# A change to a kernel

A Trainium2 kernel in raw Bass. Each change is traced through the code before it is run; then its result is given, and at the end why.

## The inputs

The reference program's inputs, by name, type and shape:

~~~text
L0_attn_x: float32 [4, 2048, 256]
L0_attn_w_qkv: float32 [768, 256]
L0_attn_w_out: float32 [256, 256]
L0_ffn_w_router: float32 [8, 256]
L0_ffn_w_gate: float32 [512, 256]
L0_ffn_w_down: float32 [8, 256, 512]
L0_c: float32 [4, 256]
L0_wmod: float32 [256, 1536]
~~~

## The kernel

This version passes the check below. Parts that the changes do not touch are left out, as marked.

~~~python
from contextlib import ExitStack
import concourse.bass as bass
from concourse import mybir
F32 = mybir.dt.float32
BF16 = mybir.dt.bfloat16
F32R = mybir.dt.float32r
I32 = mybir.dt.int32
ALU = mybir.AluOpType
ACT = mybir.ActivationFunctionType
AX_X = mybir.AxisListType.X
P = 128
D = 256
DC = D // P
H = 16
DH = D // H
HC = H // DC
VW = 32
CH = P // 2
SW = DH + 1
SPLIT = ((0, 0), (0, 1), (1, 0))
BATCH = 4
SEQ = 2048
TOK = BATCH * SEQ
TILES = TOK // P
GT = 4
GROUPS = TILES // GT
GW = GT * P
TPB = SEQ // P
GPB = TPB // GT
E = 8
F = 512
FC = F // P
CAP = 1280
SLOTS = E * CAP
ROW = D + 4 + D
BW = 256
BS = CAP // BW
EARLY = 8
RUN = (0, 1, 2)
PLACED = 6
BIG = 1.0e5
LN_EPS = 1e-5
DEN_EPS = 1e-6
NR = 28
def adaln_block(nc, x, wqkv, wo, wr, wg, wd, c, wmod, out, xe, mod_rows):
    with ExitStack() as ctx:
        def sb(name, shape, dt=F32):
            return ctx.enter_context(nc.sbuf_tensor(name, shape, dt))
        def ps(name):
            return ctx.enter_context(nc.psum_tensor(name, [P, 512], F32))
        def sem(name):
            return ctx.enter_context(nc.semaphore(name))
        X = sb("X", [P, TILES, D])
        QT = sb("QT", [P, 2, DC, GW])
        QM = sb("QM", [P, 2, 2, DC, P])
        KT = sb("KT", [P, 2, DC, GW])
        VA = sb("VA", [P, 2, GT, H, SW])
# ... lines 58 to 62 left out
        EX = sb("EX", [P, 2, GW])
# ... lines 64 to 67 left out
        AK = sb("AK", [P, 2 * D])
# ... lines 69 to 79 left out
        MB = sb("MB", [P, BATCH, 4, D])
# ... lines 81 to 83 left out
        before = sb("before", [P, P], BF16)
# ... lines 85 to 129 left out
        with ExitStack() as attention:
            Sm = attention.enter_context(nc.sbuf_tensor("Sm", [P, 2, H, P], F32))
        QS = sb("QS", [P, 2, FC, BW], F32R)
        KS = sb("KS", [P, 2, DC, BW], F32R)
        VS = sb("VS", [P, 2, DC, BW], F32R)
        w_d_lo = sb("w_d_lo", [P, FC, D], F32R)
        Smf = Sm[:].rearrange("p a h i -> p (a h i)")
        def Smh(tp):
            return Sm[:, tp].rearrange("p h i -> p (h i)")[:, 0:H * CH].rearrange("p (r m i) -> p r m i", r=4, i=CH)
# ... lines 139 to 156 left out
        WD = [[wq_flat[:, k * 1024:(k + 1) * 1024].rearrange("p (f n) -> p f n", f=FC) for k in range(2)],
# ... lines 158 to 160 left out
        XT = [a.rearrange("p (k c n) -> p k c n", k=2, c=DC)
# ... lines 162 to 166 left out
        PM = ctx.enter_context(nc.psum_tensor("PM", [P, 2, 512], F32))
        PJ, MD = [PJ0[:], PM[:, 0, :]], PM[:, 1, :]
        SCW = ctx.enter_context(nc.psum_tensor("SCW", [P, 4, 512], F32))
        SC = [SCW[:, k, :] for k in range(2)]
        KR, MA = SCW[:, 2, :], SCW[:, 3, :]
        OB = SCW[:, :, 2 * P:2 * P + DC * CH].rearrange("p (b k) (c i) -> p k b c i", k=2, c=DC)
        SB = ps("SB")
# ... lines 174 to 178 left out
        def pos_of(g):
            return last_pos if g == GROUPS - 1 else pos_pj if g == GROUPS - 2 else pos_sb
# ... lines 181 to 218 left out
        state_full = sem("state_full")
        state_read = sem("state_read")
        sbd_half = sem("sbd_half")
        sbd_done = sem("sbd_done")
# ... lines 223 to 230 left out
        x1_done = sem("x1_done")
# ... lines 232 to 244 left out
        lgt_full = sem("lgt_full")
        lgt_done = sem("lgt_done")
        lg_full = sem("lg_full")
        taken = sem("taken")
# ... lines 249 to 273 left out
        N_CONST = 13
        block = ctx.enter_context(nc.Block())
        def at_least(eng, s, n):
            if not (isinstance(n, int) and n <= 0):
                eng.wait_ge(s, n)
        def run_slots(slot, early=None):
            for n in range(-8, TILES + 10):
                slot(n // 8, n % 8, n)
                if early and n < 8:
                    early(n + 8)
        def tile_ok(n):
            return 0 <= n < TILES
        def routing(n):
            late = {TILES - 3: "pick", TILES - 2: "place", TILES - 1: "pick", TILES: "place"}
            if n in late:
                return GROUPS - 3 + (n - TILES + 3) // 2, late[n]
            return n // 4 - 2, ("columns", "first", "second", "place")[n % 4]
        def group_ok(n):
            return 0 <= n < GROUPS
        def head(cc, r, s):
            return cc * HC + 2 * r + s
        def lgt_of(g):
            return (PJ[1] if g == GROUPS - 2 else MD)[:, 0:P]
        def part(k):
            return slice(CH * k, CH * k + CH)
        @block.sync
        def _(sp):
            xg = x.rearrange("(g t p) d -> g p t d", t=GT, p=P)
            sp.dma_start(X[:, 0:GT, :], xg[0]).then_inc(x_in[0], 16)
            sp.wait_ge(x_in[0], 16)
            sp.dma_start(wmod_sb[:, :, 2 * D:6 * D], wmod[:, :, 2 * D:6 * D]).then_inc(wm_in[1], 16)
            sp.dma_start(X[:, GT:2 * GT, :], xg[1]).then_inc(x_in[1], 16)
            sp.wait_ge(wr_zero, 1)
            for dst, src in ((w_o[:], wo), (w_r[:, :, 0:E], wr), (w_g_raw, wg)):
                sp.dma_start(dst, src).then_inc(w_in, 16)
            def load_rows_of(g):
                sp.wait_ge(x_in[g % 2], g // 2 * 16)
                sp.dma_start(X[:, g * GT:(g + 1) * GT, :], xg[g]).then_inc(x_in[g % 2], 16)
            for g in range(2, 4):
                load_rows_of(g)
            sp.wait_ge(gate_fix, 5)
            sp.dma_start(mod_rows, mod12.rearrange("p k d -> p (k d)")).then_inc(mb_in, 16)
            sp.wait_ge(mb_in, 16)
            sp.dma_start(MB[:].rearrange("p b k d -> p b (k d)"),
# ... lines 318 to 320 left out
            def leave(g):
                k = g % 2
                sp.wait_ge(x1_done, g * GT + GT)
                sp.dma_start(out[g * GW:(g + 1) * GW, :].rearrange("(t p) d -> p t d", p=P),
                             X[:, g * GT:(g + 1) * GT, :]).then_inc(stored, 16)
                if g % GPB < 2:
                    at_least(sp, sent[k], g // 2 * 128)
                    sp.dma_start(Hrow[:, k, :, D + 4:ROW],
                                 MB[:, g // GPB, 3, :].unsqueeze(1).to_broadcast([P, GT, D])).then_inc(gb_in[k], 16)
            sp.wait_ge(w_lo, 1)
            sp.wait_ge(mb_in, 32)
            for g in range(GROUPS):
                leave(g)
                if group_ok(g + EARLY):
                    load_rows_of(g + EARLY)
            def load_wd(ep, k, n):
                if n >= 1:
                    sp.wait_ge(wd_hi, ep * 2 + k - 1)
                    sp.wait_ge(wd_lo, ep * 2 + k - 1)
                sp.dma_start(WD_raw[k].rearrange("p f n -> p (f n)"),
                             wd[bass.ds((ep * 2 + k) * P, P), :]).then_inc(wd_in[k], 16)
# ... lines 342 to 347 left out
            def load_rows(ep, s, n):
                S = ep * (2 * BS) + s
                if n >= BS:
                    sp.wait_ge(ys_done, 2 * (S - BS) + 2)
                sp.dma_start(Xr[s % BS],
                             xe[bass.ds(S * BW, BW), :].rearrange("(a p) r -> p a r", p=P)
                             ).then_inc(rows_in[s % BS], 16)
            def expert_pair(ep, n):
                for s in range(2 * BS):
                    if s % BS == 0 and not (n == 0 and s == 0):
                        load_wd(ep, s // BS, n)
                    load_rows(ep, s, 10 * n + s)
# ... lines 360 to 363 left out
        def _(pool):
# ... lines 365 to 396 left out
            def breather(k):
                pool.tensor_tensor(idle[:, k:k + 1], mhalf[:, 0:1], mhalf[:, 0:1], ALU.add).then_inc(breath, 1)
            def slot_(it, j, n):
                T = it * 8 + j
                G = it * 2 + j // 4
                gn, q, gp, tp = n // 4, j % 4, (j // 4) % 2, j % 2
                leaving = q < 2 and group_ok(gn - 3)
                def departure(g):
                    at_least(pool, rested, g)
                    pool.wait_ge(gb_in[g % 2], 16 * (g // GPB + 1))
                    pool.wait_ge(route, NR * g + NR)
                    pool.wait_ge(numbered, g + 1)
                    if g >= GROUPS - 2:
                        pool.wait_ge(rows_out, 2 * (g - GROUPS + 2) + 2)
                    pool.tensor_tensor(idle[:, 5:6], mhalf[:, 0:1], mhalf[:, 0:1], ALU.add).then_inc(rested, 1)
                    if g == 0:
                        pool.wait_ge(init_out, 16)
                if leaving and q == 0 and gn < GROUPS:
                    departure(gn - 3)
                def number(g):
                    pool.iota(Hrow[:, g % 2, :, D + 2:D + 3].rearrange("p t o -> p (t o)"), [[P, GT]], base=g * GW,
                              channel_multiplier=1, allow_small_or_imprecise_dtypes=True).then_inc(numbered, 1)
                def modulate():
# ... lines 420 to 423 left out
                    if gn >= 3 and q == 2:
                        pool.wait_ge(sent[hp], 128 * ((it - 1) if gp == 0 else it))
                    if q == 2:
                        number(gn - 1)
# ... lines 428 to 441 left out
                def send_row(t, k, par=1 - gp):
                    pool.indirect_dma_start(
                        xe, bass.IndirectOffsetOnAxis(sloti[:, par, k, t:t + 1], 0), Hrow[:, par, t, :], None,
                        bounds_check=last_slot, oob_is_err=False).then_inc(sent[par], 16)
                def low_part(cidx):
                    pool.wait_ge(h_hi, 2 * (G + 1) + cidx + 1)
                    pool.tensor_tensor(hT[:, 1, cidx, :], hT_raw[:, cidx, :], hT[:, 0, cidx, :].bitcast(F32),
                                       ALU.subtract).then_inc(h_lo, 1)
# ... lines 450 to 459 left out
                def last_deviations(t0, t1, part):
                    ts = slice(t0, t1)
                    pool.wait_ge(vpe2, GROUPS - 1 + part)
                    pool.tensor_tensor(rs2[:, ts], vp2[:, ts], mhalf[:, ts], ALU.pow).then_inc(pow2, 1)
                    pool.wait_ge(pow2, GROUPS - 1 + part)
                    pool.tensor_tensor(nb2[:, ts], nm2[:, ts], rs2[:, ts], ALU.mult).then_inc(rstd2, 1)
# ... lines 466 to 489 left out
                def deviations(rs, vp, nm, nb, s_vp, s_pow, s_rstd, count):
                    pool.wait_ge(s_vp, count)
                    pool.tensor_tensor(rs[:], vp[:], mhalf[:], ALU.pow).then_inc(s_pow, 1)
                    pool.wait_ge(s_pow, count)
                    pool.tensor_tensor(nb[:], nm[:], rs[:], ALU.mult).then_inc(s_rstd, 1)
# ... lines 495 to 528 left out
            def down_lo(ep, k):
                pool.wait_ge(wd_hi, ep * 2 + k + 1)
                pool.tensor_tensor(WD[k][1], WD_raw[k], WD[k][0].bitcast(F32), ALU.subtract).then_inc(wd_lo, 1)
            def give_back(ep, s, n):
                S = ep * (2 * BS) + s
# ... lines 534 to 557 left out
        def _(act):
# ... lines 559 to 579 left out
            def stage1_transposed(G, cidx):
                N = G + 1
                act.wait_ge(pj_full, 8 * N + cidx + 1)
                at_least(act, h_lo, 2 * (N - 1) + cidx + 1)
                b = N // 4
                act.activation(hT_raw[:, cidx, :], PJ[cidx][:], ACT.Identity, scale=saca[:, DC + cidx, b:b + 1],
                               bias=saca[:, cidx, b:b + 1]).then_inc(h_raw, 1)
            def stage1_hi(G, cidx):
                N = G + 1
                act.wait_ge(h_raw, 2 * N + cidx + 1)
                act.activation(hT[:, 0, cidx, :], hT_raw[:, cidx, :], ACT.Copy).then_inc(h_hi, 1)
            def stage1_qk(G, m, npar, n_next):
                N = G + 1
                act.wait_ge(pj_full, 8 * N + m + 3)
                if n_next >= 1 or m >= 2:
                    act.wait_ge(phi_done, 4 * N + m - 1)
                if n_next >= 2:
                    act.wait_ge(av_done, 4 * (N - 1))
                dst = KT if m < 2 else QT
                act.activation(EX[:, m % 2, :], PJ[m % 2][:], ACT.Exp)
                act.activation(dst[:, npar, m % 2, :], PJ[m % 2][:], ACT.Relu).then_inc(pj_read, 1)
            def normalise(dst, t, xt, rs, nb, s_ready):
                act.activation(dst, X[:, xt, :], ACT.Identity,
                               scale=rs[:, t:t + 1], bias=nb[:, t:t + 1]).then_inc(s_ready, 1)
            def ln2_norm(G, gn):
                act.wait_ge(rstd2, G)
                if gn >= 2:
                    act.wait_ge(h2_scaled, 4 * (G - 1))
                for t in range(GT):
                    normalise(N2[:, t, :], t, (G - 1) * GT + t, rs2, nb2, n2_ready)
            def last_norm(t):
                act.wait_ge(rstd2, GROUPS - 1 + (1 if t < GT - 1 else 2))
                act.wait_ge(pj_full, 8 * (GROUPS - 1) + 2)
                normalise(N1[:, t, :], t, (GROUPS - 1) * GT + t, rs2, nb2, n2_ready)
            def columns_scaled(cidx, cols, full):
                act.wait_ge(h2t_full, full)
                act.wait_ge(col2_done, 1)
                act.activation(h2T[:, cidx, cols], PJ[cidx][:, cols], ACT.Identity,
                               scale=saca2[:, DC + cidx:DC + cidx + 1],
                               bias=saca2[:, cidx:cidx + 1]).then_inc(h2t_done, 1)
            def rows_kept(g, half):
                late = g - GROUPS + 2
                act.wait_ge(sent[g % 2], 128 * (GROUPS // 2 - 1))
                act.wait_ge(back_full, 2 * late + half + 1)
                act.activation(Hrow[:, g % 2, 2 * half:2 * half + 2, 0:D],
                               PJ[half * late][:].rearrange("p (t d) -> p t d", t=2), ACT.Copy).then_inc(rows_out, 1)
            def weights(g):
                act.wait_ge(route, NR * g + 8)
                act.activation(ee[:], lp[:], ACT.Exp).then_inc(gexp, 1)
                act.activation(e12[:, 1, :], m2[:], ACT.Exp).then_inc(gexp, 1)
                if g >= 2:
                    act.wait_ge(sent[g % 2], 128 * (g // 2))
                act.activation(Hrow[:, g % 2, :, D + 3:D + 4], rk[:, 0, :].unsqueeze(2), ACT.Copy,
                               scale=-1.0, bias=float(E)).then_inc(gexp, 1)
# ... lines 634 to 647 left out
            def ln1_norm(G, gl):
                L = G + 2
                act.wait_ge(rstd1, L + 1)
                if gl >= 1:
                    act.wait_ge(pj_full, 8 * (L - 1) + 2)
                for t in range(GT):
                    normalise(N1[:, t, :], t, L * GT + t, rs1, nb1, n1_ready)
            def logits_kept(g):
                act.wait_ge(lgt_full, g + 1)
                act.activation(lgT[:], lgt_of(g), ACT.Copy).then_inc(lgt_done, 1)
            def take(dst, src, s_full, g):
                act.wait_ge(s_full, g + 1)
                act.activation(dst[:], src, ACT.Copy).then_inc(taken, 1)
            def next_tile_queries(n):
                q1, g1 = (n + 1) % 4, (n + 1) // 4
                act.wait_ge(phi_done, 4 * g1 + 4)
                if n >= 1:
                    act.wait_ge(sc_full, n)
                for odd in range(2):
                    act.activation(QM[:, (n + 1) % 2, odd], QT[:, g1 % 2, :, q1 * P:(q1 + 1) * P], ACT.Copy,
                                   scale=parity[:, odd:odd + 1]).then_inc(q_masked, 1)
            def columns_and_keys(n):
                c0, c1 = (0 if tile_ok(n - 1) else D), (2 * D if tile_ok(n + 1) else D)
                act.wait_ge(ak_full, n + 2)
                at_least(act, op_full, n - 1)
                at_least(act, state_full, n + 1 if tile_ok(n) else n)
                act.activation(AK[:, c0:c1], MD[:, c0:c1], ACT.Copy).then_inc(ak_done, 1)
            def stage1_v(G, u, npar, n_next):
                N = G + 1
                act.wait_ge(pj_full, 8 * N + u + 7)
                if n_next >= 2:
                    act.wait_ge(av_done, 4 * (N - 1))
                act.activation(VA[:, npar, 2 * u:2 * u + 2, :, 0:DH],
                               PJ[u][:].rearrange("p (t h e) -> p t h e", t=2, h=H),
                               ACT.Copy).then_inc(pj_read, 1)
            def slot_(it, j, n):
                T, G = n, n // 4
                gn, q, gp = n // 4, n % 4, (n // 4) % 2
                npar, nx = 1 - gp, n // 4 + 1
                if n >= TILES:
                    if n == TILES:
                        last_group()
                    return
                stage1 = group_ok(nx)
                g, step = routing(n)
                routed = group_ok(g)
                if n == TILES - 1:
                    logits_kept(g)
                if routed and step in ("first", "pick"):
                    take(lg, lg_ps[:, :, 0:E], lg_full, g)
                if tile_ok(n) and tile_ok(n + 1) and q == 0:
                    next_tile_queries(n)
                if n >= -1:
                    columns_and_keys(n)
                if routed and step == "columns":
                    for k, cidx in enumerate((1, 0) if g < GROUPS - 2 else (0, 1)):
                        act.wait_ge(h2t_full, 2 * g + k + 1)
                        if g >= 1:
                            act.wait_ge(lg_full, g)
                        act.activation(h2T[:, cidx, :], PJ[cidx][:], ACT.Copy).then_inc(h2t_done, 1)
                if n == -1:
                    act.wait_ge(dve_setup, 2)
                    next_tile_queries(n)
                if stage1:
                    if q == 1:
                        stage1_qk(G, 0, npar, nx)
                    elif q == 2:
                        stage1_qk(G, 2, npar, nx)
                    elif q == 3:
                        stage1_v(G, 0, npar, nx)
                if n == TILES - 2:
                    act.wait_ge(lg_full, GROUPS - 2)
                    for cidx in range(DC):
                        columns_scaled(cidx, slice(0, GW), 2 * (GROUPS - 2) + cidx + 1)
                if n == TILES - 1:
                    rows_kept(GROUPS - 2, 0)
                if stage1 and q == 0:
                    stage1_transposed(G, 0)
                if tile_ok(n):
                    act.wait_ge(av_done, T + 1)
                    at_least(act, on_full, T)
                    act.activation(OTs[:].rearrange("p b c k i -> p k b c i"), OB, ACT.Copy
                                   ).then_inc(ot_done, 1)
                if routed and step == "columns":
                    logits_kept(g)
                if stage1 and q == 0:
                    stage1_hi(G, 0)
                    stage1_transposed(G, 1)
                    stage1_hi(G, 1)
                if tile_ok(n) and tile_ok(n + 1) and q != 0:
                    next_tile_queries(n)
                if group_ok(gn - 1) and q == 1:
                    ln2_norm(G, gn)
                if n == TILES - 1:
                    rows_kept(GROUPS - 2, 1)
                if q == 3 and group_ok(gn + 2):
                    ln1_norm(G, gn + 2)
                if stage1:
                    if q == 1:
                        stage1_qk(G, 1, npar, nx)
                    elif q == 2:
                        stage1_qk(G, 3, npar, nx)
                    elif q == 3:
                        stage1_v(G, 1, npar, nx)
                if routed and (step == "second" or step == "pick"):
                    weights(g)
            act.wait_ge(dve_setup, 1)
            run_slots(slot_, early)
            def hidden(ep, s, n):
                S = ep * (2 * BS) + s
                for hh in range(2):
                    act.wait_ge(gate_full, 2 * S + hh + 1)
                    if n >= 2:
                        act.wait_ge(hid_lo, 2 * (S - 2) + hh + 1)
                        act.wait_ge(y_full, 2 * (S - 1))
                    f = slice(2 * hh, 2 * hh + 2)
                    act.activation(hid_raw[s % 2][:, f, :], SC[hh].rearrange("p (f n) -> p f n", f=2),
                                   ACT.Silu).then_inc(silu_done, 1)
                    act.wait_ge(silu_done, 2 * S + hh + 1)
                    act.activation(hid[s % 2][0][:, f, :], hid_raw[s % 2][:, f, :], ACT.Copy).then_inc(hid_hi, 1)
            def slots_hi(ep, s, n):
                S = ep * (2 * BS) + s
                act.wait_ge(xt_full, S + 1)
                if n >= 2:
                    act.wait_ge(gate_full, 2 * (S - 1))
                act.activation(XT[s % 2][:, 0].rearrange("p c n -> p (c n)"), PJ[s % 2][:],
                               ACT.Copy).then_inc(xt_hi, 1)
            def down_hi(ep, k, n):
                act.wait_ge(wd_in[k], 16 * (ep + 1))
                if n >= 1:
                    act.wait_ge(y_full, 2 * (ep * 2 + k - 1) * BS)
                act.activation(WD[k][0], WD_raw[k], ACT.Copy).then_inc(wd_hi, 1)
            def step_b(ep, s, n, last):
                if not (last and s >= 2 * BS - 2):
                    slots_hi(*((ep, s + 2) if s + 2 < 2 * BS else (ep + 1, s + 2 - 2 * BS)), n + 2)
                if not (last and s == 2 * BS - 1):
                    e1, s1 = (ep, s + 1) if s + 1 < 2 * BS else (ep + 1, 0)
                    hidden(e1, s1, n + 1)
                if s % BS == 1 and not (last and s >= BS):
                    down_hi(*((ep, 1, n // 10) if s < BS else (ep + 1, 0, 1)))
            down_hi(0, 0, 0)
            for s in range(2):
# ... lines 790 to 799 left out
        def _(dve):
# ... lines 801 to 840 left out
            def masked_scores(T):
                dve.wait_ge(sc_full, T + 1)
                at_least(dve, av_done, T - 1)
                if T == 0:
                    dve.wait_ge(dve_setup, 5)
                for b in range(2):
                    dve.tensor_tensor(Smh(T % 2)[:, 2 * b:2 * b + 2],
                                      SCW[:, 2 * b:2 * b + 2, 0:2 * P].rearrange("p r (m i) -> p r m i", i=CH),
                                      tri64[:].unsqueeze(1).unsqueeze(1).to_broadcast([P, 2, 4, CH]),
                                      ALU.mult).then_inc(sm_done, 1)
            def normalise_heads(T, first, second):
                on = MD.rearrange("p (h w) -> p h w", h=H)
                dve.wait_ge(on_full, T + 1)
                dve.tensor_scalar(den[:].unsqueeze(2), on[:, :, DH:DH + 1], DEN_EPS, None, ALU.max).then_inc(den_done, 1)
                first()
                dve.wait_ge(den_done, T + 1)
                dve.reciprocal(rden[:], den[:]).then_inc(rden_done, 1)
                second()
                dve.wait_ge(rden_done, T + 1)
                at_least(dve, ak_full, T + 1)
                dve.tensor_tensor(An[:], on[:, :, 0:DH], rden[:].unsqueeze(2).to_broadcast([P, H, DH]),
                                  ALU.mult).then_inc(an_done, 1)
            def state_at(m):
                return Sbd[:, m % 4].rearrange("p c s w -> p (c s) w")[:, :, 0:SW]
            def state(n, first, second):
# ... lines 866 to 871 left out
                dve.tensor_tensor(Snew[:], PM[:, :, 0:DC * 2 * SW].rearrange("p k (h w) -> p k h w", h=DC * 2),
                                  headmask[:].unsqueeze(1).to_broadcast([P, 2, DC * 2, SW]), ALU.mult
                                  ).then_inc(state_read, 1)
                first()
                dve.wait_ge(state_read, t + 1)
                dve.tensor_tensor(state_at(2 * t + 1), state_at(2 * t), Snew[:, 0], ALU.add).then_inc(sbd_half, 1)
                second()
# ... lines 879 to 883 left out
            def phi(G, m, npar):
                N = G + 1
                dst = (KT if m < 2 else QT)[:, npar, m % 2, :]
                dve.wait_ge(pj_read, 6 * N + m + 1)
                dve.scalar_tensor_tensor(dst, dst, 1.0, EX[:, m % 2, :], ALU.add, ALU.min).then_inc(phi_done, 1)
            one_each = e12[:, 0, :].unsqueeze(2)
            def ln_tail(st, mv, vp, nm, s_ag, s_vp, count):
                for t in range(GT):
                    dve.bn_aggr(mv[:, t, :], st[:, t, :]).then_inc(s_ag, 1)
                dve.wait_ge(s_ag, 4 * count)
                dve.scalar_tensor_tensor(nm[:].unsqueeze(2), mv[:, :, 0:1], -1.0, one_each, ALU.mult, ALU.mult)
                dve.scalar_tensor_tensor(vp[:].unsqueeze(2), mv[:, :, 1:2], LN_EPS, one_each, ALU.add, ALU.mult
                                         ).then_inc(s_vp, 1)
            def ln1_stats(G, gp):
                L = G + 2
                dve.wait_ge(x_in[gp], 16 * (L // 2 + 1))
                for t in range(GT):
                    dve.bn_stats(st1[:, t, :], X[:, L * GT + t, :]).then_inc(bn1, 1)
            revb = rev[:].unsqueeze(1).to_broadcast([P, GT, E])
            def wide(a):
                return a.unsqueeze(2).to_broadcast([P, GT, E])
            def done(ins):
                ins.then_inc(route, 1)
# ... lines 907 to 984 left out
            def add_out(T):
                xt = X[:, T, :]
                dve.wait_ge(op_full, T + 1)
                at_least(dve, x1_done, T)
                dve.tensor_tensor(xt, xt, SB[:, 0:D], ALU.add).then_inc(x1_done, 1)
            def row_stats(T):
                dve.wait_ge(x1_done, T + 1)
                dve.bn_stats(st2[:, T % GT, :], X[:, T, :]).then_inc(bn2, 1)
            def last_deviations(t0, t1, part, between):
                ts = slice(t0, t1)
                dve.wait_ge(n2_ready, 4 * (GROUPS - 1))
                dve.wait_ge(bn2, 4 * (GROUPS - 1) + t1)
                for t in range(t0, t1):
                    dve.bn_aggr(mv2[:, t, :], st2[:, t, :]).then_inc(ag2, 1)
                between()
                dve.wait_ge(ag2, 4 * (GROUPS - 1) + t1)
                dve.tensor_scalar(nm2[:, ts].unsqueeze(2), mv2[:, ts, 0:1], -1.0, None, ALU.mult)
                dve.tensor_scalar(vp2[:, ts].unsqueeze(2), mv2[:, ts, 1:2], LN_EPS, None, ALU.add).then_inc(vpe2, 1)
            def last_group():
                for k in range(2, 9):
                    place(GROUPS - 2, k)
                add_out(TILES - 1)
                row_stats(TILES - 1)
                last_deviations(GT - 1, GT, 2, lambda: None)
                for k in range(13):
                    choose(GROUPS - 1, k)
                for k in range(9):
                    place(GROUPS - 1, k)
            def slot_(it, j, n):
                T, G = n, n // 4
# ... lines 1015 to 1020 left out
                def between():
                    k = small[0]
                    small[0] += 1
                    if routed:
                        if step == "first" and k < 8 or step == "pick" and k < 13:
                            choose(g, k)
                        if step == "second" and k < 5:
                            choose(g, k + 8)
                        if step == "place" and k < (9 if n >= TILES - 3 else PLACED):
                            place(g, k)
# ... lines 1031 to 1084 left out
            def slots_lo(S, par):
                dve.wait_ge(xt_hi, S + 1)
                dve.tensor_tensor(XT[par][:, 1].rearrange("p c n -> p (c n)"), PJ[par][:],
                                  XT[par][:, 0].rearrange("p c n -> p (c n)").bitcast(F32),
                                  ALU.subtract).then_inc(xt_lo, 1)
            def hidden_lo(S, par):
                for hh in range(2):
                    f = slice(2 * hh, 2 * hh + 2)
                    dve.wait_ge(hid_hi, 2 * S + hh + 1)
                    dve.tensor_tensor(hid[par][1][:, f, :], hid_raw[par][:, f, :],
                                      hid[par][0][:, f, :].bitcast(F32), ALU.subtract).then_inc(hid_lo, 1)
# ... lines 1096 to 1113 left out
            def weighted_rows(ep, s):
                S, par = ep * (2 * BS) + s, s % 2
                dve.wait_ge(meta, 5 * S + 5)
                for a in range(2):
                    dve.wait_ge(y_full, 2 * S + 1 + a)
                    dve.scalar_tensor_tensor(Ys[par][:, a, :], ((MA, KR), (MD, SB))[par][a][:, 0:D],
                                             bs[par][:, 8 + a:9 + a], Xr[s % BS][:, a, D + 4:ROW],
                                             ALU.mult, ALU.mult).then_inc(ys_done, 1)
            def step_b(ep, s, n, last):
                if not (last and s + 2 >= 2 * BS):
                    slots_lo(ep * (2 * BS) + s + 2, s % 2)
                slot_meta(ep, s, n)
                if not (last and s + 1 >= 2 * BS):
                    hidden_lo(ep * (2 * BS) + s + 1, (s + 1) % 2)
                weighted_rows(ep, s)
# ... lines 1129 to 1139 left out
        def _(pe):
            mm = pe.matmul
            def spin(bank, count):
                for i in range(count):
                    pe.transpose(bank[:, (i % 4) * P:(i % 4 + 1) * P], ident[:], ident[:])
# ... lines 1145 to 1153 left out
            def modulation(hh):
                if hh == 0:
                    pe.wait_ge(wm_in[1], 16)
                for k in range(DC):
                    last = mm(SC[hh][0:BATCH, :], cS[:, k, :], wmod_sb[:, k, (2 + 2 * hh) * D:(4 + 2 * hh) * D],
                              start=(k == 0), stop=(k == DC - 1))
                last.then_inc(mod_mm, 1)
            def early(j):
                if j == 4:
                    modulation(0)
                    modulation(1)
                if j == 7:
                    pe.wait_ge(w_in, 48)
            def scores(T):
# ... lines 1168 to 1170 left out
                pe.wait_ge(q_masked, 2 * T + 2)
                at_least(pe, ot_done, T)
                for cc in range(DC):
                    for k in range(2):
                        for r in range(4):
                            rows = slice(32 * r, 32 * r + 32)
                            last = mm(SCW[part(k), r, cc * P:(cc + 1) * P],
                                      KT[rows, gp, cc, q * P + CH * k:q * P + CH * k + CH],
                                      QM[rows, T % 2, :, cc, part(k)], start=True, stop=True, skip_group_check=True)
                last.then_inc(scores_run if q in RUN else sc_full, 1)
            def columns_and_keys(n):
                at_least(pe, state_read, n + 1 if tile_ok(n) else n)
                if tile_ok(n - 1):
                    pe.wait_ge(an_done, n)
                    a = An[:].rearrange("p h e -> p (h e)")
                    for cc in range(DC):
                        last = pe.transpose(MD[:, cc * P:(cc + 1) * P], a[:, cc * P:(cc + 1) * P], ident[:])
                if tile_ok(n + 1):
                    t = n + 1
                    pe.wait_ge(phi_done, 4 * (t // 4) + 2)
                    at_least(pe, ak_done, n + 1)
                    for cc in range(DC):
                        last = pe.transpose(MD[:, D + cc * P:D + (cc + 1) * P],
                                            KT[:, (t // 4) % 2, cc, (t % 4) * P:(t % 4 + 1) * P], ident[:])
                last.then_inc(ak_full, 1)
            def from_state(T):
                q, gp = T % 4, (T // 4) % 2
                pe.wait_ge(sbd_done, T + 1)
                if q not in RUN:
                    pe.wait_ge(sm_done, 2 * T + 2)
                for other in range(2):
                    if other and q in RUN:
                        pe.wait_ge(scores_run, T // 4 * len(RUN) + RUN.index(q) + 1)
                    for cc in range(DC):
                        for r in range(4):
                            rows, half = slice(32 * r, 32 * r + 32), slice(64 * (r % 2), 64 * (r % 2) + 64)
                            k = (r + other) % 2
                            last = mm(OB[half, k, r // 2, cc, :],
                                      Sbd[rows, (2 * T + k) % 4, cc, :, :].rearrange("p s w -> p (s w)"),
                                      QT[rows, gp, cc, q * P + CH * k:q * P + CH * k + CH], start=(cc == 0), stop=False,
                                      skip_group_check=True)
                if q in RUN:
                    last.then_inc(sc_full, 1)
            def from_tile(T):
                q, gp = T % 4, (T // 4) % 2
                if q % 2 == 0:
                    pe.wait_ge(pj_read, 6 * (T // 4) + 5 + q // 2)
                pe.wait_ge(sm_done, 2 * T + 2)
                for cc in range(DC):
                    for b in range(2):
                        for k in range(2):
                            for a in range(4):
                                r, s = 2 * b + a // 2, a % 2
                                last = mm(OB[32 * a:32 * a + SW, k, b, cc, :], VA[part(k), gp, q, head(cc, r, s), :],
                                          Smh(T % 2)[part(k), r, 2 * cc + s, :], start=False, stop=True,
                                          skip_group_check=True)
                last.then_inc(av_done, 1)
            def add_to_state(n, g, routed, step):
                t = n + 1
                q, gp = t % 4, (t // 4) % 2
                pe.wait_ge(ak_done, n + 2)
                if q % 2 == 0:
                    pe.wait_ge(pj_read, 6 * (t // 4) + 5 + q // 2)
                N = n // 4 + 1
                if n >= 0:
                    if n % 4 == 0:
                        pe.wait_ge(pj_read, 6 * (n // 4) + 6)
                    elif group_ok(N):
                        if n % 4 == 1:
                            pe.wait_ge(h_raw, 2 * N + 2)
                        else:
                            pe.wait_ge(pj_read, 6 * N + 2 * (n % 4) - 2)
                    if routed and step == "columns":
                        pe.wait_ge(h2t_done, 2 * g + (1 if g < GROUPS - 2 else 2))
                    if routed and step in ("first", "pick"):
                        pe.wait_ge(taken, g + 1)
                    if n == TILES - 2:
                        pe.wait_ge(h2t_done, 2 * (GROUPS - 2) + 2)
                else:
                    pe.wait_ge(pj_read, 4)
                for cc in range(DC):
                    for k in range(2):
                        for r in range(4):
                            h = head(cc, r, 0)
                            last = mm(PM[32 * r:32 * r + 32, k, cc * 2 * SW:(cc + 1) * 2 * SW],
                                      Kn[part(k), cc * P + 32 * r:cc * P + 32 * r + 32],
                                      VA[part(k), gp, q, h:h + 2, :].rearrange("p s w -> p (s w)"),
                                      start=True, stop=True, skip_group_check=True)
                last.then_inc(state_full, 1)
            def head_rows(T):
                pe.wait_ge(ot_done, T + 1)
                pe.wait_ge(state_read, min(T + 2, TILES))
                g, step = routing(T)
                if group_ok(g) and step == "columns":
                    pe.wait_ge(lgt_done, g + 1)
                for i in range(4):
                    cc, b = i // 2, i % 2
                    last = pe.transpose(MD[:, i * P:(i + 1) * P], OTs[:, b, cc].rearrange("p k i -> p (k i)"), ident[:])
                last.then_inc(on_full, 1)
            def out_product(T):
                if T % TPB == 0:
                    pe.wait_ge(w_og_done, T // TPB + 1)
                pe.wait_ge(ak_done, T + 3)
                at_least(pe, x1_done, T)
                g, step = routing(T + 1)
                if group_ok(g) and step == "place" and g < GROUPS - 2:
                    pe.wait_ge(route, NR * g + 15)
                for cc in range(DC):
                    last = mm(SB[:, 0:D], ATs[:, cc, :], w_ogs[T // TPB % 2][:, cc, :], start=(cc == 0), stop=(cc == DC - 1))
                last.then_inc(op_full, 1)
            def stage1_transposes(G, gn, cidx):
                N = G + 1
                if cidx == 0:
                    pe.wait_ge(n1_ready, 4 * N + 4)
                    at_least(pe, pj_read, 6 * N)
                    if group_ok(gn - 2):
                        pe.wait_ge(h2t_done, 2 * (G - 2) + 2)
                elif G >= 0:
                    pe.wait_ge(state_read, 4 * G + 2)
                for t in range(GT):
                    last = pe.transpose(PJ[cidx][:, t * P:(t + 1) * P], N1[:, t, cidx * P:(cidx + 1) * P], ident[:])
                last.then_inc(pj_full, 1)
            def stage1_qk(G, m):
                N = G + 1
# ... lines 1295 to 1301 left out
                for i, (hp, wp) in enumerate(SPLIT):
                    for cc in range(DC):
                        if m == 0 and hp == 1:
                            pe.wait_ge(h_lo, 2 * N + cc + 1)
                        last = mm(PJ[m % 2][:], w_qkv[:, wp, cc, (m + 2) % 4 * P:((m + 2) % 4 + 1) * P], hT[:, hp, cc, :],
                                  start=(cc + i == 0), stop=(cc == DC - 1 and i == len(SPLIT) - 1))
                last.then_inc(pj_full, 1)
            def stage1_v(G, u):
                N = G + 1
                pe.wait_ge(pj_read, 6 * N + 3 + u)
                for t in range(2):
                    for cc in range(DC):
                        for i, (hp, wp) in enumerate(SPLIT):
                            last = mm(PJ[u][:, t * D:(t + 1) * D],
                                      hT[:, hp, cc, (2 * u + t) * P:(2 * u + t + 1) * P],
                                      w_qkv[:, wp, cc, 2 * D:3 * D], start=(cc + i == 0),
                                      stop=(cc == DC - 1 and i == len(SPLIT) - 1))
                last.then_inc(pj_full, 1)
            def h2_transposes(g, gn):
                if g >= GROUPS - 2:
                    pe.wait_ge(n2_ready, 4 * g + 4)
                else:
                    pe.wait_ge(h2_done, 4 * g + 4)
                if 1 <= g < GROUPS - 2:
                    pe.wait_ge(route, NR * (g - 1) + 15)
                if group_ok(gn) and g < GROUPS - 2:
                    pe.wait_ge(pj_read, 6 * gn + 6)
                else:
                    pe.wait_ge(h2t_done, 2 * g)
                if g == GROUPS - 2:
                    pe.wait_ge(col2_done, 1)
                for cc in (1, 0) if g < GROUPS - 2 else (0, 1):
                    for t in range(GT):
                        row = N2 if g == GROUPS - 2 else Hrow[:, g % 2]
                        last = pe.transpose(PJ[cc][:, t * P:(t + 1) * P], row[:, t, cc * P:(cc + 1) * P], ident[:])
                    last.then_inc(h2t_full, 1)
            def second_columns():
                pe.wait_ge(mb_in, 32)
                pe.wait_ge(h2t_done, 2 * (GROUPS - 2))
                pe.wait_ge(pj_read, 6 * GROUPS)
                for m in range(2 * DC):
                    last = pe.transpose(PJ[0][:, m * P:(m + 1) * P],
                                        MB[:, BATCH - 1, 1 + m // DC, (m % DC) * P:(m % DC + 1) * P], ident[:])
                last.then_inc(col2_full, 1)
            def logits(g):
                pe.wait_ge(state_read, TILES if g == GROUPS - 2 else 4 * g + 10)
                pe.wait_ge(h2t_done, 2 * g + 2)
                for cc in range(DC):
                    for t in range(GT):
                        last = mm(lgt_of(g)[32 * t:32 * t + 32, :], w_r[:, cc, :], h2T[:, cc, t * P:(t + 1) * P],
                                  start=(cc == 0), stop=(cc == DC - 1), skip_group_check=True)
                last.then_inc(lgt_full, 1)
            def logit_rows(g, gn):
                pe.wait_ge(lgt_done, g + 1)
                if group_ok(gn + 1):
                    pe.wait_ge(h_raw, 2 * (gn + 1) + 2)
                pe.transpose(PJ[1][:, P:2 * P], lgT[:], ident[:]).then_inc(lg_full, 1)
            def rows_back(g, half):
                late = g - GROUPS + 2
                pe.wait_ge(h2t_done, 2 * g + 2 + 2 * late)
                if late == 0:
                    at_least(pe, rows_out, half)
                for t in (2 * half, 2 * half + 1):
                    for cc in range(DC):
                        last = pe.transpose(PJ[half * late][:, (t % 2) * D + cc * P:(t % 2) * D + (cc + 1) * P],
                                            h2T[:, cc, t * P:(t + 1) * P], ident[:])
                last.then_inc(back_full, 1)
            def last_columns(t0, t1):
                pe.wait_ge(n2_ready, 4 * (GROUPS - 1) + t1)
                pe.wait_ge(rows_out, 2)
                pe.wait_ge(route, NR * (GROUPS - 2) + 15)
                for cc in range(DC):
                    for t in range(t0, t1):
                        last = pe.transpose(PJ[cc][:, t * P:(t + 1) * P], N1[:, t, cc * P:(cc + 1) * P], ident[:])
                    last.then_inc(h2t_full, 1)
            def last_logits(t0, t1):
                pe.wait_ge(ot_done, TILES)
                pe.wait_ge(h2t_done, 2 * GROUPS + (0 if t0 == 0 else 2))
                for t in range(t0, t1):
                    for cc in range(DC):
                        last = mm(last_lg[:, t, :], h2T[:, cc, t * P:(t + 1) * P], w_r[:, cc, :],
                                  start=(cc == 0), stop=(cc == DC - 1), skip_group_check=True)
                if t1 == GT:
                    last.then_inc(lgt_full, 1)
# ... lines 1386 to 1399 left out
            def positions(g, gn):
                pe.wait_ge(route, NR * g + 13)
                if g < GROUPS - 2:
                    pe.wait_ge(x1_done, 4 * gn + (3 if g < GROUPS - 3 else 2) - 1)
                elif g == GROUPS - 2:
                    pe.wait_ge(taken, g + 1)
# ... lines 1406 to 1412 left out
            def slot_(it, j, n):
                G, gn, q = n // 4, n // 4, n % 4
                stage1 = group_ok(gn + 1)
                g, step = routing(n)
                routed = group_ok(g)
                if n >= TILES:
                    if n == TILES:
                        last_group()
                    return
                if tile_ok(n):
                    if n > 0:
                        scores(n)
                    if q in RUN:
                        from_state(n)
                if routed and step in ("first", "pick"):
                    logit_rows(g, gn)
                if n >= -1:
                    columns_and_keys(n)
                if n == TILES - 3:
                    second_columns()
                if routed and step == "columns":
                    h2_transposes(g, gn)
                if stage1:
                    if q == 1:
                        stage1_qk(G, 0)
                    elif q == 2:
                        stage1_qk(G, 2)
                    elif q == 3:
                        stage1_v(G, 0)
                if routed and step == "place":
                    positions(g, gn)
                if n == TILES - 2:
                    h2_transposes(GROUPS - 2, gn)
                if n == TILES - 1:
                    rows_back(GROUPS - 2, 0)
                if tile_ok(n) and q not in RUN:
                    from_state(n)
                if q == 0 and tile_ok(n - 1):
                    out_product(n - 1)
                if n >= -1 and tile_ok(n + 1):
                    add_to_state(n, g, routed, step)
                if stage1 and q == 0:
                    stage1_transposes(G, gn, 0)
                if tile_ok(n):
                    from_tile(n)
                if routed and step == "columns":
                    logits(g)
                if n == -1:
                    scores(0)
                if stage1 and q == 0:
                    stage1_transposes(G, gn, 1)
                if q > 0 and tile_ok(n - 1):
                    out_product(n - 1)
                if tile_ok(n):
                    head_rows(n)
                if stage1 and q > 0 and n >= -1:
                    pe.wait_ge(state_read, n + 2)
                if stage1:
                    if q == 1:
                        if group_ok(gn - 2):
                            pe.wait_ge(taken, G - 2 + 1)
                        stage1_qk(G, 1)
                    elif q == 2:
                        stage1_qk(G, 3)
                    elif q == 3:
# ... lines 1478 to 1487 left out
            pe.wait_ge(rested, GROUPS)
            spin(SB, 100)
            def slot_columns(ep, s, n):
                S, par = ep * (2 * BS) + s, s % 2
                pe.wait_ge(rows_in[s % BS], 16 * (ep * 2 + s // BS + 1))
                if n >= 2:
                    pe.wait_ge(xt_lo, S - 1)
                for cc in range(DC):
                    for a in range(2):
                        last = pe.transpose(PJ[par][:, cc * BW + a * P:cc * BW + (a + 1) * P],
                                            Xr[s % BS][:, a, cc * P:(cc + 1) * P], ident[:])
                last.then_inc(xt_full, 1)
# ... lines 1500 to 1512 left out
            def down(ep, s, n):
# ... lines 1514 to 1519 left out
                for a in range(2):
                    for f in range(FC):
                        for i, (hp, wp) in enumerate(SPLIT):
                            last = mm(((MA, KR), (MD, SB))[par][a][:, 0:D], hid[par][hp][:, f, a * P:(a + 1) * P],
                                      WD[k][wp][:, f, :], start=(f + i == 0),
                                      stop=(f == FC - 1 and i == len(SPLIT) - 1))
                    last.then_inc(y_full, 1)
            def step_b(ep, s, n, last):
                for ahead, part in ((2, slot_columns), (1, gate)):
                    if not (last and s + ahead >= 2 * BS):
                        part(*((ep, s + ahead) if s + ahead < 2 * BS else (ep + 1, s + ahead - 2 * BS)), n + ahead)
                down(ep, s, n)
            slot_columns(0, 0, 0)
# ... lines 1533 to 1541 left out
def kernel(L0_attn_x, L0_attn_w_qkv, L0_attn_w_out, L0_ffn_w_router, L0_ffn_w_gate, L0_ffn_w_down, L0_c, L0_wmod):
# ... lines 1543 to 1545 left out
    def chunked(a):
        a = np.asarray(a)
        return np.ascontiguousarray(a.reshape(DC, P, -1).transpose(1, 0, 2))
    wdn = np.asarray(L0_ffn_w_down).transpose(0, 2, 1).reshape(E, FC, P, D).transpose(0, 2, 1, 3)
    arrays = {
# ... lines 1551 to 1560 left out
    ins = [nc.dram_tensor(k, a.shape, F32, kind="ExternalInput").ap() for k, a in arrays.items()]
    out = nc.dram_tensor("out", (TOK, D), F32, kind="ExternalOutput").ap()
    xe = nc.dram_tensor("slot_rows", (SLOTS, ROW), F32, kind="Internal").ap()
    mod_rows = nc.dram_tensor("mod_rows", (BATCH, 4 * D), F32, kind="Internal").ap()
    adaln_block(nc, *ins, out, xe, mod_rows)
    r = run_bass_kernel_spmd(nc, [arrays], core_ids=[0])
    return np.asarray(r.results[0]["out"]).reshape(BATCH, SEQ, D)
~~~

## The check

Each version is built for the chip and then run in the instruction-level simulator with its race detector on. The run must end, and the outputs must be finite and agree with the reference within bounds. A version can fail by a data race, a semaphore race, a deadlock, NaN or inf, wrong values, a read of memory that it has not written, or a refusal by the build. The simulator fills memory that was never written with NaN and refuses most reads of bytes that still belong to an earlier tile.

## Change 1, to the kernel above

~~~diff
--- before.py
+++ after.py
@@ -293,7 +293,7 @@
         def head(cc, r, s):
             return cc * HC + 2 * r + s
         def lgt_of(g):
-            return (PJ[1] if g == GROUPS - 2 else MD)[:, 0:P]
+            return PJ[1][:, 0:P] if g == GROUPS - 2 else SB[:, 3 * P:4 * P]
         def part(k):
             return slice(CH * k, CH * k + CH)
         @block.sync
@@ -721,13 +721,13 @@
                         columns_scaled(cidx, slice(0, GW), 2 * (GROUPS - 2) + cidx + 1)
                 if n == TILES - 1:
                     rows_kept(GROUPS - 2, 0)
-                if stage1 and q == 0:
-                    stage1_transposed(G, 0)
                 if tile_ok(n):
                     act.wait_ge(av_done, T + 1)
                     at_least(act, on_full, T)
                     act.activation(OTs[:].rearrange("p b c k i -> p k b c i"), OB, ACT.Copy
                                    ).then_inc(ot_done, 1)
+                if stage1 and q == 0:
+                    stage1_transposed(G, 0)
                 if routed and step == "columns":
                     logits_kept(g)
                 if stage1 and q == 0:
@@ -1260,9 +1260,6 @@
             def head_rows(T):
                 pe.wait_ge(ot_done, T + 1)
                 pe.wait_ge(state_read, min(T + 2, TILES))
-                g, step = routing(T)
-                if group_ok(g) and step == "columns":
-                    pe.wait_ge(lgt_done, g + 1)
                 for i in range(4):
                     cc, b = i // 2, i % 2
                     last = pe.transpose(MD[:, i * P:(i + 1) * P], OTs[:, b, cc].rearrange("p k i -> p (k i)"), ident[:])
@@ -1344,7 +1341,10 @@
                                         MB[:, BATCH - 1, 1 + m // DC, (m % DC) * P:(m % DC + 1) * P], ident[:])
                 last.then_inc(col2_full, 1)
             def logits(g):
-                pe.wait_ge(state_read, TILES if g == GROUPS - 2 else 4 * g + 10)
+                if g == GROUPS - 2:
+                    pe.wait_ge(state_read, TILES)
+                else:
+                    at_least(pe, lgt_done, g)
                 pe.wait_ge(h2t_done, 2 * g + 2)
                 for cc in range(DC):
                     for t in range(GT):
@@ -1449,11 +1449,13 @@
                     from_state(n)
                 if q == 0 and tile_ok(n - 1):
                     out_product(n - 1)
+                if tile_ok(n) and q == 0:
+                    from_tile(n)
                 if n >= -1 and tile_ok(n + 1):
                     add_to_state(n, g, routed, step)
                 if stage1 and q == 0:
                     stage1_transposes(G, gn, 0)
-                if tile_ok(n):
+                if tile_ok(n) and q > 0:
                     from_tile(n)
                 if routed and step == "columns":
                     logits(g)
~~~

### Trace

1. The diff, hunk by hunk.
- `lgt_of`: for g < GROUPS-2 the logits move from `MD[:, 0:P]` (bank 1 of `PM`) to `SB[:, 3 * P:4 * P]`. The g = 14 case keeps `PJ[1]`.
- ACT `slot_`: the `OTs` copy now precedes `stage1_transposed(G, 0)`.
- `head_rows`: loses `pe.wait_ge(lgt_done, g + 1)`.
- `logits`: `state_read >= 4g+10` becomes `lgt_done >= g` for g < 14.
- PE `slot_`: at q = 0 `from_tile(n)` moves ahead of `add_to_state` and `stage1_transposes(…, 0)`.

2. Operands. `SB` is made by `ps("SB")` as [P, 512] fp32, exactly one 2 KiB bank. Columns 384 to 511 are inside it. Each logits matmul writes 32 partitions at 32t by 128 columns, so quadrants 0 to 3 are all written. ACT may read PSUM, so `logits_kept` stays legal. No allocation grows.

3. Does `start=(cc == 0)` in `logits` damage an open group in `SB`? The Trainium skill's PSUM page says the first matmul clears has_written bits, not data, over the bank in the quadrants written. `out_product(n-1)` has issued both its cc matmuls before `logits`, and matmuls complete in program order, so its sums are finished. The four t groups have separate quadrants. The bits do no harm.

4. Is ACT's move a cycle with PE? Take n = 8, q = 0, g = 0. ACT waits `av_done >= 9` before `stage1_transposed`. PE reaches `from_tile(8)` after `scores(8)`, `from_state(8)`, `columns_and_keys(8)`, `h2_transposes(0)` and `out_product(7)`. The last wants `ak_done >= 10`, which ACT's `columns_and_keys(8)` gives earlier in its slot. `from_tile(8)` wants `pj_read >= 17` (VA for tile 8, from ACT's slot 7) and `sm_done >= 18`. None needs the `h_raw` that ACT now produces later. No cycle between these two engines.

5. Does DVE enter a cycle? `masked_scores(8)` wants `sc_full >= 9`, given by `from_state(8)` because q = 0 is in `RUN`. If DVE ran `state` for this slot before `masked_scores(8)`, the moved `from_tile` would block `add_to_state(8)`. The DVE slot order is left out. At q = 3, however, `from_state` waits `sm_done >= 2T+2` ahead of `add_to_state`, so that slot's masked scores already must come before that slot's state. Nothing printed suggests another order for q = 0.

6. Are the OB sums intact with `from_tile` earlier? Its `start=False` matmuls still follow `from_state(n)` on PE. `add_to_state` writes `PM` and the transposes write `PJ[0]`, neither of them `SCW`. `sm_done` orders the read of `Sm`. ACT's copy waits `av_done` and `on_full`. Sound.

7. Does `head_rows` still need `lgt_done`? It writes `MD`, which for g < 14 no longer holds logits, and retains `ot_done` and `state_read`. For g = 14 the logits were in `PJ[1]` already. The removal leaves `MD` safe.

8. Can the next `out_product` write the bank of `SB` before ACT reads the logits? In slot 9 `out_product(8)` waits `ak_done >= 11`, from ACT's `columns_and_keys(9)`. `logits_kept(0)` is in ACT's slot 8, ahead of that on a strict FIFO queue, and its reading activation precedes the one carrying the increment. The next `out_product`'s write to the bank of `SB` is ordered after that read by `pe.wait_ge(ak_done, T + 3)`.

9. `lgT` reuse: ACT's h2T copies wait `lg_full >= g` before `logits_kept(g)`, so `logit_rows(g-1)` has read `lgT`. The same wait guards `h2T`. The added `lgt_done >= g` concerns only the preceding group: for g = 0 it disappears, for g = 5 it wants 5.

10. Now the new neighbour in `SB`. `out_product(n-1)` writes `SB[:, 0:D]` and raises `op_full` to n. DVE's `add_out(n-1)` waits `op_full >= n` and reads `SB[:, 0:D]`, then raises `x1_done` to n. What keeps PE's `logits` off this bank until that read ends? The columns differ (0–255 against 384–511), but the skill's PSUM page says that two engines in one bank and quadrant at once collide even at disjoint columns.

11. Test with n = 8, g = 0. `out_product(7)` itself waits only `x1_done >= 7`, which covers `add_out(6)`. What follows on PE is:
- `from_tile(8)`: `sm_done >= 18` and `pj_read >= 17`;
- `add_to_state(8)`: `ak_done >= 10`, `pj_read >= 18`, `h2t_done >= 1`;
- `stage1_transposes(…, 0)`: `n1_ready`, `pj_read`, `h2t_done`;
- `logits(0)`: `h2t_done >= 2`.
None waits `x1_done >= 8`. ACT's h2T copies wait `h2t_full` and, for later groups, `lg_full`, neither of which comes from `add_out(7)`.

12. Could `sm_done >= 18` order it indirectly? Only if DVE issues `add_out(7)` before `masked_scores(8)`. The order at q = 0 is left out. At q = 1 and 2, `from_tile(n)` comes before `out_product(n-1)` on PE, and at q = 3 `from_state(n)` waits `sm_done` before it. There `masked_scores(n)` must precede `add_out(n-1)`. If q = 0 uses the same DVE order, `sm_done` says nothing about `add_out(7)`.

13. The removed wait was `state_read >= 4g+10`, that is 10 for n = 8: DVE's `state` of this slot. That later DVE instruction may have covered `add_out(7)` by queue order; now it is gone. `positions` waits `x1_done`, though for its own hidden target, while `logits` takes no such wait. ACT's `logits_kept` read of `SB` likewise has no order against DVE's read.

14. Middle trip n = 32, g = 6: `add_out(31)` needs `x1_done = 32`, while `out_product(31)` waited only 31. Last trip n = 60, g = 13: `add_out(59)` is again unguarded by any printed wait. At n = 60 `stage1` is false, so even fewer instructions stand between `out_product(59)` and `logits(13)`.

15. Weighing: the reordering looks free of cycles, and the next `out_product` is held behind ACT's read of the logits by `ak_done`. The remaining fault is PE writing the `SB` bank while DVE may still read it for `add_out(n-1)`, with only the hidden DVE order able to close it. Values would otherwise stay right because columns are disjoint. The forecast is a PSUM bank conflict reported as a data race, first at n = 8.

Verdict before the run: it fails with a data race (chance of passing: 33 in 100).

### Result

The version failed with a data race.

~~~text
PsumBankConflict: PSUM bank conflict (core 0): DVE READ(SB) and the earlier PE WRITE(SB) both use PSUM bank 7, partitions 0-31, and nothing orders them: the earlier instruction is PE instruction #1017 and engine DVE is only synchronized with PE instructions through #1008.
Prior Instruction I-8929 :  PE Matmult out=[dt.float32@SB_set+384:[[512, 32], [1, 128]]] in=[dt.float32@h2T_set+512:[[1024, 128], [1, 128]], dt.float32@w_r_set+32:[[64, 128], [1, 32]]] start_tensor_calc=False stop_tensor_calc=True tile_size=(128, 32) tile_position=(0, 0) 
Current Instruction I-4281 : DVE TensorTensor wait:S[x1_done]>=7 out=[dt.float32@X_set+1792:[[16384, 128], [1, 256]]] in=[dt.float32@X_set+1792:[[16384, 128], [1, 256]], dt.float32@SB_set:[[512, 128], [1, 256]]] op=AluOpType.add  update:S[x1_done]++1
~~~

## Trying a fix

Steps 10 and 11 found it: DVE's I-4281 reads `SB_set` columns 0–255 into `X_set+1792`, tile 7, so it is `add_out(7)`; PE's #1017, I-8929, is `logits(0)` at `SB_set+384`, partitions 0-31. DVE is synchronized only through #1008; PE needs `x1_done` at 8.

~~~diff
--- before.py
+++ after.py
@@ -1346,4 +1346,5 @@
                 else:
                     at_least(pe, lgt_done, g)
+                    pe.wait_ge(x1_done, 4 * g + 8)
                 pe.wait_ge(h2t_done, 2 * g + 2)
                 for cc in range(DC):
~~~

For n = 4g + 8, `add_out(n - 1)` raises `x1_done` to exactly 4g + 8, so `logits(g)` now follows its read of bank 7. The risk is a cycle: `out_product(n - 1)` already precedes the wait, and DVE reached `add_out(7)` synchronized only through #1008, so it needed nothing later from PE. The next `add_out` follows `ak_done`, after `logits_kept`. A second conflict with the left-out `pos_sb` users stays possible, but `route` waits likely cover it. Chance of passing: 86 in 100.

The patched version passed the check.

The run confirms that `x1_done` at 4g + 8 gives enough order, without a deadlock; the patched version was not run on a chip. It cures the fault with one wait, and the logits stay in `SB`. It gives up the overlap of `logits(g)`, and of what PE issues after it, with `add_out(4 * g + 7)`. "`route` waits likely cover it" rested partly on the left-out `pos_sb`. The case g = 14 writes `PJ[1]` and needs no such wait.

## Why change 1 failed

The rule is the Trainium skill's PSUM page: accesses by two engines to one bank and quadrant must be kept apart, even at disjoint columns. Before change 1, logits lay in `MD`, a different bank from `SB`, and `state_read >= 4g+10` ordered them after DVE's `state` read of `PM`. On a chip the failing version could go wrong: the page says such overlap raises an error and can corrupt reads.

The trace in hindsight. Steps 10 and 11 decided it.

Step 13 is false in "its own hidden target": the target is printed, `4 * gn + (3 if g < GROUPS - 3 else 2) - 1`, which is 10 for g = 0. Its hedge that `state_read` 10 "may have covered `add_out(7)`" is likely wrong: counting back four logits matmuls and four transposes from the reported write fits `state_full` as DVE's last synchronization, which places `state(8)` first.

Step 14 is false in "`add_out(31)` needs `x1_done = 32`": it waits for 31 and raises to 32.

Step 15 is false for a chip in "Values would otherwise stay right because columns are disjoint": a colliding read can return wrong data at disjoint columns too.

Steps 5 and 12 rested on the left-out DVE slot order; the message settles that nothing hidden orders this pair. The second pair in step 13, ACT's `logits_kept` against DVE's read, is closed in the patched version too: `logits_kept` waits `lgt_full`, which now comes after the `x1_done` wait.

To carry over. When a matmul result moves into spare columns of a PSUM bank already in use, check that the new accesses are ordered with every read or write by another engine in the same bank and quadrant, not just with those of the same columns.
